# A change to a kernel

A Trainium2 kernel in raw Bass. Each change is traced through the code before it is run; then its result is given, and at the end why.

## The inputs

The reference program's inputs, by name, type and shape:

~~~text
x: float32 [6250, 64]
src: int32 [206250]
dst: int32 [206250]
edge_attr_16: float32 [206250, 16]
edge_attr_64: float32 [206250, 64]
L0_gnn_W_edge: float32 [64, 16]
L0_gnn_b_edge: float32 [64]
L0_gnn_W1: float32 [64, 64]
L0_gnn_b1: float32 [64]
L0_gnn_gamma: float32 [64]
L0_gnn_beta: float32 [64]
L0_gnn_W2: float32 [64, 64]
L0_gnn_b2: float32 [64]
L1_gnn_M_W: float32 [64, 128]
L1_gnn_M_b: float32 [64]
L1_gnn_U_W: float32 [64, 128]
L1_gnn_U_b: float32 [64]
~~~

## The kernel

This version passes the check below. Parts that the changes do not touch are left out, as marked.

~~~python
from contextlib import ExitStack
import numpy as np
import concourse.bass as bass
from concourse import mybir
F32 = mybir.dt.float32
BF16 = mybir.dt.bfloat16
I32 = mybir.dt.int32
ALU = mybir.AluOpType
ACT = mybir.ActivationFunctionType
AX_X = mybir.AxisListType.X
N = 6250
D = 64
# ... lines 13 to 15 left out
NODE_P = 125
NODE_COLS = N // NODE_P
P = 128
BATCH = 31
TILES = 1612
BATCHES = TILES // BATCH
TURNS = BATCHES // 2
WINDOW = 128
CAP = 128
# ... lines 25 to 27 left out
HALF_ROW = ROW // 2
CHUNK = 4
CHUNKS = [(t, min(CHUNK, BATCH - t)) for t in range(0, BATCH, CHUNK)]
QUARTER = 2 * CHUNK
QUARTERS = [(t, min(QUARTER, BATCH - t)) for t in range(0, BATCH, QUARTER)]
HALF = 4
HALVES = [(j, min(HALF, NODE_COLS - j)) for j in range(0, NODE_COLS, HALF)]
UNIT = 2 * HALF
UNITS = [(j, min(UNIT, NODE_COLS - j)) for j in range(0, NODE_COLS, UNIT)]
NH = len(HALVES)
NU = len(UNITS)
# ... lines 39 to 43 left out
PASS_WINDOW = 512
PASSES = -(-N // PASS_WINDOW)
ACC_COLS = PASSES * PASS_WINDOW
# ... lines 47 to 60 left out
for _name, _width in (("identity", P), ("iota", WINDOW), ("ones", P), ("w_edge", D), ("b_edge", D), ("b2", D), ("m_b", D), ("w1_twice", 2 * D),
                      ("w2_twice", 2 * D), ("m_node_twice", 2 * D), ("m_edge", D), ("u_node_twice", 2 * D), ("u_sum", D),
# ... lines 63 to 65 left out
class DenseSems:
    def __init__(self, sem, layer):
        def own(what):
            return sem(f"{what}_l{layer}")
        self.e_landed = [own(f"e_landed_s{s}") for s in range(2)]
# ... lines 71 to 76 stand in the diff
        self.relu_done = own("relu_done")
        self.dst_matched = own("dst_matched")
        self.scattered = own("scattered")
# ... lines 80 to 85 stand in the diff
            return sem(f"general_{what}")
        self.acc_landed = own("acc_landed")
        self.batch_landed = own("batch_landed")
        self.rows_landed = own("rows_landed")
        self.gathers_begun = own("gathers_begun")
        self.projected = own("projected")
        self.added = own("added")
        self.relu_done = own("relu_done")
        self.dst_set = own("dst_set")
        self.dst_matched = own("dst_matched")
        self.scattered = own("scattered")
        self.window_copied = own("window_copied")
        self.weighting_begun = own("weighting_begun")
        self.weighted = own("weighted")
        self.accumulated = own("accumulated")
def evacuated(m, c):
    return m * 16 + (2 * c + 6)
def halves(m, i):
# ... lines 104 to 111 stand in the diff
    acc_kept = [nc.dram_tensor(f"acc_kept_l{layer}", (D, N), F32, kind="Internal").ap() for layer in range(2)]
    store = nc.dram_tensor("edge_store", (BATCHES * GROUP_ROWS, ROW), F32, kind="Internal").ap()
    store_groups = store.rearrange("(g r) c -> g r c", r=GROUP_ROWS)
    with ExitStack() as ctx:
        def sb(name, shape, dt=F32):
            return ctx.enter_context(nc.sbuf_tensor(name, shape, dt))
# ... lines 118 to 124 left out
        ident_b = sb("ident_b", [P, P], BF16)
        lower_b = sb("lower_b", [P, P], BF16)
        iota_p = sb("iota_p", [P, 2])
        first_row = sb("first_row", [P, BATCHES])
        minus_base = sb("minus_base", [P, BATCHES])
        marks = sb("marks", [P, TILES, 2])
        column = sb("column", [P, TILES])
        acc = sb("acc", [D, ACC_COLS])
# ... lines 133 to 139 stand in the diff
        col_match = sb("col_match", [P, BATCH, NODE_COLS], BF16)
        counted = sb("counted", [P, BATCH + 1, RANK_COLS])
        equal = sb("equal", [P, 480], BF16)
# ... lines 143 to 146 left out
        rank_top = sb("rank_top", [P, BATCHES])
# ... lines 148 to 156 left out
        base_int = sb("base_int", [1, BATCHES], I32)
# ... lines 158 to 168 left out
        arena = sb("arena", [P, 2 * e_cols + 2 * turned_cols])
        attr_cols = 4 * QUARTER * P
        side = sb("side", [P, attr_cols + len(CHUNKS) * CHUNK * ROW])
        def cols(region, at, n, rows_n=P):
            return region[0:rows_n, at:at + n]
# ... lines 174 to 181 left out
        at = 2 * nodes_cols + turned_cols
        idx_all = cols(arena, at, TILES).bitcast(I32)
        dst_all = cols(arena, at + TILES, TILES).bitcast(I32)
        attr_buf = cols(side, 0, attr_cols, KD).rearrange("k (s e) -> k s e", s=len(QUARTERS))
        stage = cols(side, attr_cols, len(CHUNKS) * CHUNK * ROW).rearrange("p (c t r) -> p c t r", t=CHUNK, r=ROW)
        edge = [cols(arena, s * e_cols, e_cols).rearrange("p (j r) -> p j r", r=HALF_ROW) for s in range(2)]
        at = 2 * e_cols
        dst_match = cols(arena, at, 2 * UNIT * WINDOW).rearrange("p (s t w) -> p s t w", s=2, w=WINDOW)
        at += 2 * UNIT * WINDOW
# ... lines 191 to 196 stand in the diff
        dst_match_g = cols(arena, BATCH * (P + 2 * D), PASS_WINDOW)
        window_g = cols(arena, BATCH * (P + 2 * D) + PASS_WINDOW, PASS_WINDOW, D)
        rows_g = cols(side, 0, BATCH * D)
        ps_b = [ps(f"ps_b{s}", [P, 512]) for s in range(2)]
        ps_r = [ps(f"ps_r{s}", [P, 512]) for s in range(2)]
        ps_p = [ps(f"ps_p{s}", [P, 512]) for s in range(2)]
        ps_w = ps("ps_w", [P, 512])
        ps_c = ps("ps_c", [P, 512])
# ... lines 205 to 210 stand in the diff
        par_landed = sem("par_landed")
        w_zeroed = sem("w_zeroed")
# ... lines 213 to 242 left out
        sp_released = sem("sp_released")
# ... lines 244 to 279 left out
        dense_sems = [DenseSems(sem, layer) for layer in range(2)]
# ... lines 281 to 284 left out
        def if_general(eng, general):
            eng.wait_ge(windows_ready, 1)
            more = eng.value_load(flag_int[0:1, 0:1], min_val=0, max_val=1)
# ... lines 288 to 294 left out
        def _(sp):
            def load_attr(m, quarter):
                t, nt = QUARTERS[quarter]
# ... lines 298 to 301 left out
            def next_attr(m):
                for quarter in range(len(QUARTERS)):
                    sp.wait_ge(projected, (m - 1) * len(CHUNKS) + (2 * quarter + 2))
                    sp.sem_inc(sp_released, 1)
                    load_attr(m, quarter)
            def fill(m, s):
                to = store_groups[bass.ds(m, 1), 0:CAP * NODE_COLS, :].rearrange("a (p r) c -> p (a r c)", p=P)
# ... lines 309 to 311 left out
            def load_edges(layer, m, s):
                at = layer * D
                sp.dma_start(edge[s], store_groups[bass.ds(m, 1), 0:CAP * NODE_COLS, at:at + HALF_ROW]
                             .rearrange("a (p j) c -> p (a j) c", j=NODE_COLS)).then_inc(dense_sems[layer].e_landed[s], 16)
            def group_landed(m):
                for c, (t, nt) in enumerate(CHUNKS):
                    sp.wait_ge(landed[c], m * 16 * nt + 16 * nt)
                    sp.sem_inc(sp_released, 1)
            def store_nodes(layer):
# ... lines 321 to 323 left out
                    sp.dma_start(rows_of[:, j:j + m, :], sq[layer][:, j:j + m, :]).then_inc(table_stored[layer], 16)
                sp.wait_ge(started[layer], 2 * len(START_GROUPS))
# ... lines 326 to 332 stand in the diff
                    sp.wait_ge(e.accumulated, (b + first) * PASSES + 1)
                    sp.sem_inc(sp_released, 1)
                    sp.dma_start(slot_idx[:, 0, :], idx[:, bass.ds(b * BATCH, BATCH)]).then_inc(e.batch_landed, 16)
                    sp.dma_start(dst_b[:, :], dst[:, bass.ds(b * BATCH, BATCH)]).then_inc(e.batch_landed, 16)
                    sp.dma_start(attr_g[0:EDGE_DIM[layer], :], attrs[layer][bass.ds(b, 1)].rearrange("a d e -> (a d) e"))\
                        .then_inc(e.batch_landed, 16)
                sp.wait_ge(e.accumulated, (first + BATCHES) * PASSES + 1)
# ... lines 340 to 356 left out
            sp.wait_ge(split_done[0], NG)
            sp.wait_ge(table_stored[0], 16 * NG)
# ... lines 359 to 391 stand in the diff
            sp.wait_ge(table_stored[1], 16 * NG)
            for g, (j, m) in enumerate(GROUPS):
# ... lines 394 to 397 left out
        def _(pool):
# ... lines 399 to 401 left out
            pool.memset(acc[:, N:ACC_COLS], 0.0).then_inc(margin_set, 1)
            pool.wait_ge(stage_set, 1)
            pool.wait_ge(margin_set, 1)
            def scatter(m, s, chunks):
                for c in chunks:
                    t, nt = CHUNKS[c]
                    for i in range(nt):
                        pool.indirect_dma_start(
                            out=store, in_=stage[:, c, i, :], in_offset=None,
                            out_offset=bass.IndirectOffsetOnAxis(ap=slot_idx[:, s, t + i:t + i + 1], axis=0),
                        ).then_inc(landed[c], 16)
            with pool.Fori(0, TURNS) as n:
                for s in range(2):
# ... lines 415 to 418 left out
                    pool.sem_inc(scatters_begun, 1)
                    scatter(m, s, range(0, 4))
                    pool.wait_ge(evacuated_n, evacuated(m, 7))
                    pool.sem_inc(scatters_begun, 1)
                    scatter(m, s, range(4, 8))
            def general(layer):
                e, first = e_general, layer * BATCHES
                with pool.Fori(0, BATCHES) as b:
                    pool.wait_ge(e.batch_landed, (b + first) * 48 + 48)
                    pool.sem_inc(e.gathers_begun, 1)
                    for t in range(BATCH):
                        pool.indirect_dma_start(
                            out=rows_g[:, t * D:(t + 1) * D], out_offset=None, in_=table[layer],
                            in_offset=bass.IndirectOffsetOnAxis(ap=slot_idx[:, 0, t:t + 1], axis=0),
# ... lines 433 to 438 left out
                                   ALU.subtract).then_inc(centred[1], 1)
            if_general(pool, lambda: general(1))
# ... lines 441 to 447 stand in the diff
            act.wait_ge(w_zeroed, 1)
            act.dma_start(w_both[0:EDGE_DIM[0], 0:D], params[0:EDGE_DIM[0], PARAMS["w_edge"]]).then_inc(w_landed, 16)
# ... lines 450 to 457 left out
            def root(layer, g):
                j, m = GROUPS[g]
                act.wait_ge(var_done[layer], g + 1)
                act.activation(ln_std[:, j:j + m], ln_var[:, j:j + m], ACT.Sqrt,
                               bias=prm("eps", NODE_P), scale=1.0 / D).then_inc(std_done[layer], 1)
            def copy_turned(layer, g):
                j, m = GROUPS[g]
                act.wait_ge(turned[layer], g + 1)
                act.activation(hT[layer][:, j // 2:(j + m) // 2, :],
                               ps_b[g % 2][:, 0:512].rearrange("f (q p) -> f q p", p=P)[:, 0:m // 2, 0:NODE_P],
                               ACT.Copy).then_inc(turn_copied[layer], 1)
            def high(layer, g):
                j, m = GROUPS[g]
                act.wait_ge(rows_ready[layer], g + 1)
                act.activation(tab[:, j:j + m, 0, :], sq[layer][:, j:j + m, :], ACT.Copy).then_inc(high_done[layer], 1)
            def middle(layer, g):
                j, m = GROUPS[g]
                act.wait_ge(rest_done[layer], g + 1)
                act.activation(tab[:, j:j + m, 1, :], part[:, g % 2, 0:m, :], ACT.Copy).then_inc(middle_done[layer], 1)
# ... lines 477 to 485 left out
            def evacuate(m, s, c, first=False):
                t, nt = CHUNKS[c]
                act.wait_ge(projected, m * len(CHUNKS) + (c + 1))
                if not first:
                    act.wait_ge(landed[c], m * 16 * nt)
                act.activation(stage[:, c, 0:nt, :].rearrange("p t (l r) -> p t l r", l=2)[:, :, :, 0:D],
                               ps_p[(s + 1 + c) % 2][:, 0:nt * P].rearrange("p (t l d) -> p t l d", l=2, d=D),
# ... lines 493 to 515 stand in the diff
                    act.wait_ge(e.added, (b + first) * 4 + 4)
                    act.activation(msg_g, pre_g, ACT.Relu).then_inc(e.relu_done, 1)
                    with act.Fori(0, PASSES) as q:
                        act.wait_ge(e.scattered, ((b + first) * PASSES + q) * BATCH + (BATCH + 1))
                        act.activation(window_g, ps_w[0:D, 0:PASS_WINDOW], ACT.Copy).then_inc(e.window_copied, 1)
# ... lines 521 to 534 left out
                copy_turned(0, g)
            start_acc(0)
# ... lines 537 to 547 stand in the diff
            act.wait_ge(bn_v, 5)
            for step in range(-1, NG + 4):
# ... lines 550 to 562 left out
                    high(1, step - 3)
                if step >= 4:
# ... lines 565 to 573 stand in the diff
            def turn(layer, g):
                j, m = GROUPS[g]
# ... lines 576 to 578 left out
                for i in range(m // 2):
                    last = pe.transpose(ps_b[g % 2][:, i * P:i * P + NODE_P],
                                        xc[layer][:, j + 2 * i:j + 2 * i + 2, :].rearrange("p h d -> p (h d)"),
                                        prm("identity", NODE_P)[:, 0:NODE_P])
                last.then_inc(turned[layer], 1)
            def node_rows(to, features, weights, g):
                j, m = GROUPS[g]
                for i in range(m // 2):
                    last = pe.matmul(to[0:NODE_P, 2 * i * D:2 * (i + 1) * D], features[:, j // 2 + i, :],
# ... lines 588 to 596 left out
            def prefix(m, s):
                pe.wait_ge(col_matched, m + 1)
                pe.wait_ge(evacuated_n, evacuated(m, 6) - 16)
                for t in range(BATCH):
                    last = pe.matmul(ps_p[s][:, 0:NODE_COLS], lower_b[:, :], col_match[:, t, :],
                                     start=(t == 0), stop=(t == BATCH - 1))
                last.then_inc(prefixed, 1)
            def project(m, s, c):
                t, nt = CHUNKS[c]
# ... lines 606 to 610 left out
                for i in range(nt):
                    e = (c % 2 * CHUNK + i) * P
# ... lines 613 to 672 stand in the diff
                with pe.Fori(0, BATCHES) as b:
                    pe.wait_ge(e.batch_landed, (b + first) * 48 + 48)
                    for t in range(BATCH):
                        last = pe.matmul((ps_b + ps_r)[t // 8][:, t % 8 * D:(t % 8 + 1) * D], attr_g[0:kd, t * P:(t + 1) * P],
                                         weights, start=True, stop=True)
                    last.then_inc(e.projected, 1)
                    pe.wait_ge(e.relu_done, (b + first) + 1)
                    pe.sem_inc(e.weighting_begun, 1)
                    with pe.Fori(0, PASSES) as q:
                        pe.wait_ge(e.window_copied, (b + first) * PASSES + q + 1)
                        for t in range(BATCH):
                            pe.wait_ge(e.dst_matched, ((b + first) * PASSES + q) * BATCH + (t + 1))
                            pe.matmul(ps_w[0:D, 0:PASS_WINDOW], msg_g[:, t * D:(t + 1) * D], dst_match_g,
                                      start=(t == 0), stop=(t == BATCH - 1)).then_inc(e.scattered, 1)
                        pe.wait_ge(e.window_copied, (b + first) * PASSES + q + 2)
                        pe.wait_ge(e.accumulated, (b + first) * PASSES + q + 1)
                        pe.sem_inc(e.weighting_begun, 1)
                        pe.matmul(ps_p[0][0:D, 0:PASS_WINDOW], prm(("w1_twice", "u_sum")[layer], D)[:, 0:D], window_g,
                                  start=True, stop=True).then_inc(e.weighted, 1)
            for d in dense_sems:
                pe.sem_inc(d.scattered, 2)
                pe.sem_inc(d.weighted, 2)
            pe.sem_inc(e_general.scattered, 1)
            pe.wait_ge(par_landed, 16)
            pe.matmul(ps_w[:, 0:1], prm("iota", 1), prm("ones", 1)[:, 0:1], start=True, stop=True).then_inc(iota_turned, 1)
# ... lines 698 to 710 left out
            for i in range(2):
                last = pe.transpose(ps_w[0:BATCHES, P * i:P * i + P], ext[:, i, :], prm("identity"))
            last.then_inc(range_t, 1)
            pe.wait_ge(range_v, 5)
            for i in range(2):
                last = pe.transpose(ps_w[0:1, 256 + P * i:256 + P * i + BATCHES], lohi[0:BATCHES, 2 * i:2 * i + 1],
                                    prm("identity", BATCHES)[:, 0:BATCHES])
            last.then_inc(range_t, 1)
            pe.wait_ge(range_v, 9)
            pe.matmul(ps_w[:, 0:BATCHES], prm("ones", 1), base_row[:, :], start=True, stop=True)\
                .then_inc(range_t, 1)
            for c in range(4, len(CHUNKS)):
# ... lines 723 to 736 stand in the diff
                if step >= 2:
                    turn(1, step - 2)
                if step + 1 < NG:
# ... lines 740 to 743 left out
                    node_rows(ps_r[g % 2], zh, "w2_twice", g).then_inc(w2_done, 1)
# ... lines 745 to 748 left out
                        pe.wait_ge(rows_ready[1], g - 1)
                    node_rows(ps_p[g % 2], hT[1], "m_node_twice", g).then_inc(table_mm, 1)
# ... lines 751 to 759 stand in the diff
                if g >= 2:
                    pe.wait_ge(result_ready, g - 1)
                for i in range(m):
                    last = pe.transpose(ps_r[g % 2][0:NODE_P, i * D:(i + 1) * D], acc_nodes[:, j + i, :],
                                        prm("identity", D)[:, 0:D])
                last.then_inc(u_turned, 1)
        @block.vector
# ... lines 767 to 772 stand in the diff
                j, m = GROUPS[g]
                dve.tensor_reduce(ln_sum[:, j:j + m], xs[:, j:j + m, :], AX_X, ALU.add).then_inc(summed[layer], 1)
# ... lines 775 to 782 left out
            def variance(layer, g):
                j, m = GROUPS[g]
                dve.wait_ge(squared[layer], g + 1)
                dve.tensor_reduce(ln_var[:, j:j + m], sq[layer][:, j:j + m, :], AX_X, ALU.add).then_inc(var_done[layer], 1)
# ... lines 787 to 804 left out
            def mark(at, n, first):
# ... lines 806 to 808 left out
                dve.wait_ge(mark_step, first + 1)
                dve.tensor_scalar(marks[:, where, 0], column[:, where], -0.5 * (NODE_COLS - 1), 1.0 / NODE_COLS, ALU.add, ALU.mult)\
                    .then_inc(mark_step, 1)
                dve.wait_ge(mark_step, first + 3)
                dve.tensor_scalar(marks[:, where, 0], marks[:, where, 0], ROUND, None, ALU.add).then_inc(mark_step, 1)
                dve.wait_ge(mark_step, first + 4)
# ... lines 815 to 830 left out
            def rank_in_row(m, s):
                dve.wait_ge(rank_step, m * 13 + 2)
                at = 0
                for v, size in enumerate(LEVELS):
# ... lines 835 to 837 left out
                    to = counted[:, :, NODE_COLS + v].rearrange("p (b h t) -> p b h t", h=2, t=size)[:, :, 1, :]
# ... lines 839 to 846 left out
                at = 0
                dve.wait_ge(rank_step, m * 13 + 7)
                for v, size in enumerate(LEVELS[:-1]):
                    blocks = (BATCH + 1) // (2 * size)
                    to = counted[:, :, NODE_COLS + v].rearrange("p (b h t) -> p b h t", h=2, t=size)[:, :, 1, :]
# ... lines 852 to 854 left out
            def slots(m, s):
# ... lines 856 to 860 left out
                dve.tensor_reduce(rank[:, :], counted[:, 0:BATCH, :], AX_X, ALU.add).then_inc(rank_step, 1)
                dve.wait_ge(rank_step, m * 13 + 12)
                dve.tensor_scalar(slot_f[:, :], rank[:, :], float(CAP), float(NODE_COLS), ALU.min, ALU.mult).then_inc(rank_step, 1)
                dve.tensor_reduce(rank_top[:, bass.ds(m, 1)], rank[:, :], AX_X, ALU.max).then_inc(rank_top_set, 1)
                dve.wait_ge(rank_step, m * 13 + 13)
                dve.scalar_tensor_tensor(out=slot_idx[:, s, :], in0=slot_f[:, :], scalar=first_row[:, bass.ds(m, 1)],
                                         in1=col_loc[:, 0:BATCH], op0=ALU.add, op1=ALU.add).then_inc(slots_ready, 1)
            def window_starts():
# ... lines 869 to 879 left out
                dve.tensor_reduce(flags[:, 0:1], ps_w[0:1, 256 + P:256 + P + BATCHES], AX_X, ALU.max).then_inc(range_v, 1)
                dve.wait_ge(range_v, 6)
                dve.tensor_scalar(flags[:, 1:2], flags[:, 0:1], float(WINDOW), None, ALU.is_lt).then_inc(range_v, 1)
                dve.tensor_scalar(flags[:, 2:3], flags[:, 0:1], float(WINDOW), None, ALU.is_ge).then_inc(range_v, 1)
# ... lines 884 to 887 left out
                dve.tensor_copy(base_int[:, :], base_row[:, :]).then_inc(windows_set, 1)
                dve.wait_ge(range_t, 3)
                dve.tensor_scalar(minus_base[:, :], ps_w[:, 0:BATCHES], -1.0, None, ALU.mult).then_inc(bases_set, 1)
                dve.wait_ge(windows_set, 1)
            def general_needed():
# ... lines 893 to 895 left out
                dve.tensor_scalar(flags[:, 4:5], flags[:, 3:4], float(CAP), None, ALU.is_ge).then_inc(late_v, 1)
                dve.wait_ge(late_v, 3)
# ... lines 898 to 936 stand in the diff
                with dve.Fori(0, BATCHES) as b:
                    dve.wait_ge(e.batch_landed, (b + first) * 48 + 48)
                    for i in range(4):
                        dve.tensor_copy(dst_parts[:, :, i], dst_b[:, :]).then_inc(e.dst_set, 1)
                    dve.wait_ge(e.dst_set, (b + first) * (8 + PASSES) + 4)
                    for i in range(4):
                        dve.tensor_scalar(dst_parts[:, :, i], dst_parts[:, :, i], -float(P * i), None, ALU.add).then_inc(e.dst_set, 1)
                    dve.wait_ge(e.rows_landed, (b + first) * 16 * BATCH + 16 * BATCH)
                    dve.wait_ge(e.projected, (b + first) + 1)
                    for i in range(4):
                        w = min(512, BATCH * D - i * 512)
                        dve.tensor_tensor(pre_g[:, i * 512:i * 512 + w], (ps_b + ps_r)[i][:, 0:w],
                                          rows_g[:, i * 512:i * 512 + w], ALU.add).then_inc(e.added, 1)
                    with dve.Fori(0, PASSES) as q:
                        dve.wait_ge(e.dst_set, (b + first) * (8 + PASSES) + q + 8)
                        for t in range(BATCH):
                            dve.wait_ge(e.scattered, ((b + first) * PASSES + q) * BATCH + (t + 1))
# ... lines 954 to 959 stand in the diff
                        dve.wait_ge(e.accumulated, (b + first) * PASSES + q + 1)
                        dve.tensor_tensor(acc[:, bass.ds(q * PASS_WINDOW, PASS_WINDOW)], acc[:, bass.ds(q * PASS_WINDOW, PASS_WINDOW)],
                                          ps_p[0][0:D, 0:PASS_WINDOW], ALU.add).then_inc(e.accumulated, 1)
# ... lines 963 to 965 left out
            dve.memset(ps_c[:, WINDOW:WINDOW + 64], -1.0).then_inc(counted_set, 1)
            dve.wait_ge(par_landed, 16)
            dve.tensor_copy(iota, prm("iota")).then_inc(consts_set, 1)
            dve.tensor_scalar(first_row[:, :], prm("iota")[:, 0:BATCHES], float(GROUP_ROWS), -1.0, ALU.mult, ALU.add)\
                .then_inc(consts_set, 1)
            dve.tensor_copy(ident_b[:, :], prm("identity")).then_inc(consts_set, 1)
            dve.wait_ge(iota_turned, 1)
            dve.tensor_copy(iota_p[:, 0:1], ps_w[:, 0:1]).then_inc(consts_set, 1)
            dve.tensor_scalar(iota_p[:, 1:2], ps_w[:, 0:1], 1.0, None, ALU.add).then_inc(consts_set, 1)
            dve.wait_ge(consts_set, 5)
            dve.tensor_scalar(lower_b[:, :], prm("iota"), iota_p[:, 0:1], None, ALU.is_gt).then_inc(consts_set, 1)
# ... lines 977 to 979 left out
            dve.sem_inc(marks_set, 1)
# ... lines 981 to 987 left out
            dve.tensor_scalar(late[:, 1:2], marks[:, TILES - 1, 1:2], float(N), FAR, ALU.is_ge, ALU.mult).then_inc(mark_step, 1)
            dve.wait_ge(mark_step, 15)
            dve.tensor_tensor(column[:, TILES - 1:TILES], column[:, TILES - 1:TILES], late[:, 1:2], ALU.add).then_inc(mark_step, 1)
            dve.wait_ge(mark_step, 16)
            dve.sem_inc(marks_set, 1)
# ... lines 993 to 1013 left out
            dve.tensor_tensor(xs[:, :, :], xs[:, :, :],
                              prm("b2", NODE_P).unsqueeze(1).broadcast_to([NODE_P, NODE_COLS, D]), ALU.add)\
                .then_inc(b2_added, 1)
# ... lines 1017 to 1030 stand in the diff
            for c, (a, w) in enumerate(STAT_CHUNKS):
                dve.bn_stats(bn[:, c, :], acc[:, a:a + w]).then_inc(bn_stat, 1)
            dve.wait_ge(bn_stat, len(STAT_CHUNKS))
# ... lines 1034 to 1037 left out
            dve.tensor_tensor(bn_t[:, 2:3], bn_t[:, 1:2], prm("gamma", D), ALU.mult).then_inc(bn_v, 1)
# ... lines 1039 to 1041 left out
            dve.tensor_tensor(bn_t[:, 4:5], prm("beta", D), bn_t[:, 3:4], ALU.subtract).then_inc(bn_v, 1)
            for step in range(NG + 4):
                if step < NG:
# ... lines 1045 to 1047 left out
                    dve.tensor_tensor(xs[:, j:j + m, :], xs[:, j:j + m, :],
                                      ps_r[step % 2][0:NODE_P, 0:m * D].rearrange("p (j d) -> p j d", d=D),
                                      ALU.add).then_inc(x1_done, 1)
# ... lines 1051 to 1056 left out
                if 2 <= step < NG + 2:
# ... lines 1058 to 1060 left out
                    dve.tensor_tensor(sq[1][:, j:j + m, :],
                                      ps_p[g % 2][0:NODE_P, 0:m * D].rearrange("p (j d) -> p j d", d=D),
                                      prm("m_b", NODE_P).unsqueeze(1).broadcast_to([NODE_P, m, D]), ALU.add)\
# ... lines 1064 to 1066 left out
                if 3 <= step < NG + 3:
                    rest(1, step - 3)
                if 1 <= step < NG:
# ... lines 1070 to 1078 stand in the diff
                dve.wait_ge(u_turned, g + 1)
                dve.scalar_tensor_tensor(out=xc[1][:, j:j + m, :],
                                         in0=ps_r[g % 2][0:NODE_P, 0:m * D].rearrange("p (j d) -> p j d", d=D),
                                         scalar=0.0, in1=xs[:, j:j + m, :], op0=ALU.max, op1=ALU.add)\
# ... lines 1083 to 1097 left out
        both = np.zeros((2 * D, 2 * D), np.float32)
# ... lines 1099 to 1138 left out
~~~

## The check

Each version is built for the chip and then run in the instruction-level simulator with its race detector on. The run must end, and the outputs must be finite and agree with the reference within bounds. A version can fail by a data race, a semaphore race, a deadlock, NaN or inf, wrong values, a read of memory that it has not written, or a refusal by the build. The simulator fills memory that was never written with NaN and refuses most reads of bytes that still belong to an earlier tile. The race detector takes semaphore waits and drains, with what follows from them, as order. Queue order serves between TensorE's matmuls and transposes, except in the row-tile case below; on another engine it does not order a compute instruction's write after an earlier compute instruction's read, whatever the distance. It also counts as data races, when nothing orders them, two engines on one PSUM bank and 32-partition quadrant, reads included; two matmuls from different row tiles of one tiling mode into one bank and quadrant; and two Pool instructions in which different Q7 cores both read or both write the same 16 partitions, the cores being counted from each operand's start partition. A wait on an engine's compute instruction covers its earlier compute instructions. Most reads of SBUF or PSUM bytes last written under another tensor's name are refused, padding included.

## Change 1, to the kernel above

~~~diff
--- before.py
+++ after.py
@@ -71,6 +71,7 @@
         self.e_free = [own(f"e_free_s{s}") for s in range(2)]
         self.meta_done = own("meta_done")
         self.bcast_done = own("bcast_done")
+        self.copied = own("copied")
         self.src_matched = own("src_matched")
         self.gathered = own("gathered")
         self.rows_used = own("rows_used")
@@ -80,6 +81,7 @@
         self.window_copied = own("window_copied")
         self.weighting_begun = own("weighting_begun")
         self.weighted = own("weighted")
+        self.accumulated = own("accumulated")
 class GeneralSems:
     def __init__(self, sem):
         def own(what):
@@ -104,8 +106,6 @@
     return m * NH + (i + 1)
 def units(m, u):
     return m * NU + (u + 1)
-def row_uses(m, u):
-    return m * (NU + 1) + (u + 3)
 def build(nc, x, idx, dst, attr0, attr1, params, out):
     attrs = (attr0, attr1)
     table = [nc.dram_tensor(f"node_table_l{layer}", (N, D), F32, kind="Internal").ap() for layer in range(2)]
@@ -133,7 +133,6 @@
         xs = sb("xs", [NODE_P, NODE_COLS, D])
         tab = sb("tab", [NODE_P, NODE_COLS, 3, D], BF16)
         part = sb("part", [NODE_P, 2, GROUP, D])
-        src_match = sb("src_match", [P, 2, HALF * P], BF16)
         marks_b = sb("marks_b", [P, 2, NODE_COLS], BF16)
         dst_rel = sb("dst_rel", [P, 2, NODE_COLS])
         window = sb("window", [D, 2, WINDOW])
@@ -191,6 +190,10 @@
         pre = cols(arena, at, 2 * UNIT * D).rearrange("p (s t d) -> p s t d", s=2, d=D)
         at += 2 * UNIT * D
         msg = cols(arena, at, 2 * UNIT * D).rearrange("p (s t d) -> p s t d", s=2, d=D)
+        at += 2 * UNIT * D
+        spread_src = cols(arena, at, UNIT * P).bitcast(BF16).rearrange("p (s h e) -> p s h e", s=2, h=2)
+        at += UNIT * P
+        src_match = cols(arena, at, UNIT * P).bitcast(BF16).rearrange("p (s h e) -> p s h e", s=2, h=2)
         attr_g = cols(arena, 0, BATCH * P, D)
         pre_g = cols(arena, BATCH * P, BATCH * D)
         msg_g = cols(arena, BATCH * (P + D), BATCH * D)
@@ -205,6 +208,7 @@
         acc_pairs = acc[:, 0:N].rearrange("f (p q h) -> f h q p", h=2, q=COL_PAIRS)
         acc_nodes = acc[:, 0:N].rearrange("f (p j) -> f j p", j=NODE_COLS)
         iota = ps_c[:, 0:WINDOW]
+        ps_post = ps_c[0:D, 2 * WINDOW:3 * WINDOW]
         col_ps = [ps_c[:, WINDOW + s * 32:WINDOW + (s + 1) * 32] for s in range(2)]
         def prm(name, rows_n=P):
             return par[0:rows_n, PARAMS[name]]
@@ -326,7 +330,7 @@
                 sp.dma_start(acc_kept[layer], acc[:, 0:N]).then_inc(acc_stored[layer], 16)
             def general(layer):
                 e, d, first = e_general, dense_sems[layer], layer * BATCHES
-                sp.wait_ge(d.rows_used, row_uses(BATCHES - 1, NU))
+                sp.wait_ge(d.accumulated, BATCHES + 1)
                 sp.wait_ge(acc_stored[layer], 16)
                 sp.dma_start(acc[:, 0:N], acc_kept[layer]).then_inc(e.acc_landed, 16)
                 with sp.Fori(0, BATCHES) as b:
@@ -359,33 +363,33 @@
             sp.wait_ge(marks_set, 2)
             group_landed(0)
             load_edges(0, 0, 0)
+            def next_edges(m, s):
+                group_landed(m + 1)
+                sp.wait_ge(dense_sems[0].rows_used, m * NU + 2)
+                sp.sem_inc(sp_released, 1)
+                load_edges(0, m + 1, 1 - s)
             def step(n, s):
                 m = n * 2 + s
                 next_attr(m + 3)
+                next_edges(m, s)
                 sp.wait_ge(filled[1 - s], n * 16 + (16 if s == 0 else 32))
                 sp.sem_inc(sp_released, 1)
                 fill(m + 3, 1 - s)
-                group_landed(m + 1)
-                sp.wait_ge(dense_sems[0].rows_used, (m + 1) * (NU + 1) - NU)
-                sp.sem_inc(sp_released, 1)
-                load_edges(0, m + 1, 1 - s)
             with sp.Fori(0, TURNS - 2) as n:
                 for s in range(2):
                     step(n, s)
             step(TURNS - 2, 0)
-            for m in range(BATCHES - 2, BATCHES):
-                group_landed(m)
-                sp.wait_ge(dense_sems[0].rows_used, m * (NU + 1) - NU)
-                load_edges(0, m, m % 2)
+            for m in range(BATCHES - 3, BATCHES - 1):
+                next_edges(m, m % 2)
             if_general(sp, lambda: general(0))
-            sp.wait_ge(dense_sems[0].rows_used, row_uses(BATCHES - 1, NU))
+            sp.wait_ge(dense_sems[0].rows_used, BATCHES * NU + 2)
             for m in range(2):
                 load_edges(1, m, m)
             store_nodes(1)
             with sp.Fori(0, TURNS - 1) as n:
                 for s in range(2):
                     m = n * 2 + (s + 2)
-                    sp.wait_ge(dense_sems[1].rows_used, m * (NU + 1) - NU)
+                    sp.wait_ge(dense_sems[1].rows_used, (m - 1) * NU + 2)
                     sp.sem_inc(sp_released, 1)
                     load_edges(1, m, s)
             if_general(sp, lambda: general(1))
@@ -441,7 +445,9 @@
         @block.scalar
         def _(act):
             for d in dense_sems:
-                act.sem_inc(d.window_copied, 1)
+                act.sem_inc(d.copied, 2)
+                act.sem_inc(d.relu_done, 2)
+                act.sem_inc(d.window_copied, 2)
             act.sem_inc(e_general.window_copied, 1)
             act.sem_inc(evacuated_n, 4)
             act.dma_start(par[:, :], params).then_inc(par_landed, 16)
@@ -493,23 +499,46 @@
                                ACT.Copy).then_inc(evacuated_n, 1)
                 act.activation(stage[:, c, 0:nt, META:META + 2], marks[:, bass.ds(m * BATCH + t, nt), :], ACT.Copy)\
                     .then_inc(evacuated_n, 1)
-            def dense(layer, n, s, more=False):
-                d, m = dense_sems[layer], n * 2 + s
-                at = (1 - layer) * D
+            def read_meta(layer, n, s):
+                d, m, at = dense_sems[layer], n * 2 + s, (1 - layer) * D
                 act.wait_ge(d.e_landed[s], n * 16 + 16)
                 act.activation(marks_b[:, s, :], edge[s][:, :, at], ACT.Copy).then_inc(d.meta_done, 1)
                 act.activation(dst_rel[:, s, :], edge[s][:, :, at + 1], ACT.Identity, bias=minus_base[:, bass.ds(m, 1)])\
                     .then_inc(d.meta_done, 1)
+            def copy_spread(layer, n, s, i):
+                d, nt = dense_sems[layer], HALVES[i][1]
+                act.wait_ge(d.bcast_done, halves(n * 2 + s, i))
+                act.activation(spread_src[0:NODE_P, (s + i // 2) % 2, i % 2, 0:nt * P], ps_b[(s + i) % 2][0:NODE_P, 0:nt * P],
+                               ACT.Copy).then_inc(d.copied, 1)
+            def copy_window(layer, m, s):
+                d = dense_sems[layer]
+                act.wait_ge(d.scattered, units(m, NU - 1) + 2)
+                act.wait_ge(d.weighted, m + 1)
+                act.activation(window[:, s, :], ps_w[0:D, s * WINDOW:(s + 1) * WINDOW], ACT.Copy).then_inc(d.window_copied, 1)
+            def begin(layer):
+                read_meta(layer, 0, 0)
+                for i in range(2):
+                    copy_spread(layer, 0, 0, i)
+            def dense(layer, n, s, more=False, first=False, last=False):
+                d, m = dense_sems[layer], n * 2 + s
                 for u, (j, nt) in enumerate(UNITS):
                     slot = (s + u) % 2
-                    act.wait_ge(d.rows_used, row_uses(m, u))
+                    for i in range(2 * u + 2, min(2 * u + 4, NH)):
+                        copy_spread(layer, n, s, i)
+                    if u == NU - 1 and not last:
+                        read_meta(layer, n + s, 1 - s)
+                        for i in range(2):
+                            copy_spread(layer, n + s, 1 - s, i)
+                    act.wait_ge(d.rows_used, units(m, u) + 2)
+                    act.wait_ge(d.scattered, units(m, u))
                     act.activation(msg[:, slot, 0:nt, :], pre[:, slot, 0:nt, :], ACT.Relu).then_inc(d.relu_done, 1)
+                    if u == 2 and not first:
+                        copy_window(layer, m - 1, 1 - s)
                     if more and 2 <= u < 6:
                         evacuate(m + 2, s, 2 * u - 4)
                         evacuate(m + 2, s, 2 * u - 3)
-                act.wait_ge(d.scattered, units(m, NU - 1) + 2)
-                act.wait_ge(d.weighted, m + 1)
-                act.activation(window[:, s, :], ps_w[0:D, 0:WINDOW], ACT.Copy).then_inc(d.window_copied, 1)
+                if last:
+                    copy_window(layer, m, s)
             def general(layer):
                 e, first = e_general, layer * BATCHES
                 with act.Fori(0, BATCHES) as b:
@@ -537,11 +566,14 @@
             for c in range(len(CHUNKS)):
                 evacuate(1, 1, c)
             act.wait_ge(bases_set, 1)
-            with act.Fori(0, TURNS - 1) as n:
+            begin(0)
+            for s in range(2):
+                dense(0, 0, s, more=True, first=s == 0)
+            with act.Fori(1, TURNS - 1) as n:
                 for s in range(2):
                     dense(0, n, s, more=True)
             for s in range(2):
-                dense(0, TURNS - 1, s)
+                dense(0, TURNS - 1, s, last=s == 1)
             if_general(act, lambda: general(0))
             act.wait_ge(bn_v, 1)
             act.activation(bn_t[:, 0:1], bn_mv[:, 1:2], ACT.Sqrt, bias=prm("eps", D)).then_inc(bn_std, 1)
@@ -565,9 +597,14 @@
                     middle(1, step - 4)
             act.wait_ge(bn_h, 2 * NG)
             start_acc(1)
-            with act.Fori(0, TURNS) as n:
+            begin(1)
+            for s in range(2):
+                dense(1, 0, s, first=s == 0)
+            with act.Fori(1, TURNS - 1) as n:
                 for s in range(2):
                     dense(1, n, s)
+            for s in range(2):
+                dense(1, TURNS - 1, s, last=s == 1)
             if_general(act, lambda: general(1))
         @block.tensor
         def _(pe):
@@ -613,60 +650,76 @@
                     last = pe.matmul(ps_p[(s + 1 + c) % 2][:, i * P:(i + 1) * P], attr_buf[:, c // 2, e:e + P],
                                      w_both[:, :], start=True, stop=True)
                 last.then_inc(projected, 1)
-            def dense(layer, n, s, more=False):
-                d, m = dense_sems[layer], n * 2 + s
-                def spread_marks(i):
-                    j, nt = HALVES[i]
-                    if i == 0:
-                        pe.wait_ge(d.meta_done, m * 2 + 2)
-                    for t in range(nt):
-                        last = pe.matmul(ps_b[(s + i) % 2][0:NODE_P, t * P:(t + 1) * P],
-                                         marks_b[:, s, j + t:j + t + 1].broadcast_to([P, NODE_P]), ident_b[:, :],
-                                         start=True, stop=True)
-                    last.then_inc(d.bcast_done, 1)
-                def gather(i):
-                    j, nt = HALVES[i]
+            def spread_marks(layer, n, s, i):
+                d, m, (j, nt) = dense_sems[layer], n * 2 + s, HALVES[i]
+                if i == 0:
+                    pe.wait_ge(d.meta_done, m * 2 + 2)
+                pe.wait_ge(d.copied, halves(m, i))
+                for t in range(nt):
+                    last = pe.matmul(ps_b[(s + i) % 2][0:NODE_P, t * P:(t + 1) * P],
+                                     marks_b[:, s, j + t:j + t + 1].broadcast_to([P, NODE_P]), ident_b[:, :],
+                                     start=True, stop=True)
+                last.then_inc(d.bcast_done, 1)
+            def gather(layer, n, s, i):
+                d, m, (j, nt) = dense_sems[layer], n * 2 + s, HALVES[i]
+                u = i // 2
+                slot = (s + u) % 2
+                pe.wait_ge(d.src_matched, halves(m, i))
+                if i % 2 == 0:
+                    pe.wait_ge(d.rows_used, units(m, u))
+                for t in range(nt):
+                    to = (i % 2 * HALF + t) * D
+                    for k in range(3):
+                        last = pe.matmul(ps_r[slot][:, to:to + D], src_match[0:NODE_P, slot, i % 2, t * P:(t + 1) * P],
+                                         tab[:, j + t, k, :], start=(k == 0), stop=(k == 2))
+                if i % 2 == 1 or i == NH - 1:
+                    last.then_inc(d.gathered, 1)
+            def scatter(layer, m, s, u):
+                d, (j, nt) = dense_sems[layer], UNITS[u]
+                slot = (s + u) % 2
+                pe.wait_ge(d.relu_done, units(m, u) + 2)
+                pe.wait_ge(d.dst_matched, units(m, u))
+                if u == 0:
+                    pe.wait_ge(d.window_copied, m + 1)
+                for t in range(nt):
+                    last = pe.matmul(ps_w[0:D, s * WINDOW:(s + 1) * WINDOW], msg[:, slot, t, :], dst_match[:, slot, t, :],
+                                     start=(u == 0 and t == 0), stop=(u == NU - 1 and t == nt - 1))
+                last.then_inc(d.scattered, 1)
+            def weight(layer, m, s):
+                d = dense_sems[layer]
+                pe.wait_ge(d.window_copied, m + 3)
+                pe.wait_ge(d.accumulated, m + 1)
+                pe.sem_inc(d.weighting_begun, 1)
+                pe.matmul(ps_post, prm(("w1_twice", "u_sum")[layer], D)[:, 0:D], window[:, s, :],
+                          start=True, stop=True).then_inc(d.weighted, 1)
+            def begin(layer):
+                for i in range(2):
+                    spread_marks(layer, 0, 0, i)
+            def dense(layer, n, s, more=False, first=False, last=False):
+                m = n * 2 + s
+                for i in range(NH):
                     u = i // 2
-                    pe.wait_ge(d.src_matched, halves(m, i))
-                    if i % 2 == 0:
-                        pe.wait_ge(d.rows_used, row_uses(m, u) - 2)
-                    for t in range(nt):
-                        to = (i % 2 * HALF + t) * D
-                        for k in range(3):
-                            last = pe.matmul(ps_r[u % 2][:, to:to + D], src_match[0:NODE_P, (s + i) % 2, t * P:(t + 1) * P],
-                                             tab[:, j + t, k, :], start=(k == 0), stop=(k == 2))
-                    if i % 2 == 1 or i == NH - 1:
-                        last.then_inc(d.gathered, 1)
-                def scatter(u):
-                    j, nt = UNITS[u]
-                    slot = (s + u) % 2
-                    pe.wait_ge(d.relu_done, units(m, u))
-                    pe.wait_ge(d.dst_matched, units(m, u))
-                    if u == 0:
-                        pe.wait_ge(d.window_copied, m + 1)
-                    for t in range(nt):
-                        last = pe.matmul(ps_w[0:D, 0:WINDOW], msg[:, slot, t, :], dst_match[:, slot, t, :],
-                                         start=(u == 0 and t == 0), stop=(u == NU - 1 and t == nt - 1))
-                    last.then_inc(d.scattered, 1)
-                spread_marks(0)
-                spread_marks(1)
-                for i in range(NH):
-                    gather(i)
+                    gather(layer, n, s, i)
                     if i + 2 < NH:
-                        spread_marks(i + 2)
+                        spread_marks(layer, n, s, i + 2)
                     if more and i == 4:
                         prefix(m + 2, s)
                     if more and i >= 5:
                         project(m + 2, s, i - 5)
-                    if i % 2 == 1 and i >= 3:
-                        scatter(i // 2 - 1)
-                scatter(NU - 2)
-                scatter(NU - 1)
-                pe.wait_ge(d.window_copied, m + 2)
-                pe.wait_ge(d.rows_used, row_uses(m, NU) - 2)
-                pe.sem_inc(d.weighting_begun, 1)
-                pe.matmul(ps_r[1][0:D, 0:WINDOW], prm(("w1_twice", "u_sum")[layer], D)[:, 0:D], window[:, s, :],
-                          start=True, stop=True).then_inc(d.weighted, 1)
+                    if i == NH - 1 and not last:
+                        for k in range(2):
+                            spread_marks(layer, n + s, 1 - s, k)
+                    if i % 2 == 1 or i == NH - 1:
+                        if u >= 2:
+                            scatter(layer, m, s, u - 2)
+                        elif not first:
+                            scatter(layer, m - 1, 1 - s, NU - 2 + u)
+                    if u == 3 and i % 2 == 1 and not first:
+                        weight(layer, m - 1, 1 - s)
+                if last:
+                    for u in range(NU - 2, NU):
+                        scatter(layer, m, s, u)
+                    weight(layer, m, s)
             def general(layer):
                 e, kd, first = e_general, EDGE_DIM[layer], layer * BATCHES
                 weights = prm(("w_edge", "m_edge")[layer], kd)
@@ -723,14 +776,17 @@
                 project(1, 1, c)
             pe.wait_ge(bases_set, 1)
             pe.wait_ge(split_done[0], NG)
-            with pe.Fori(0, TURNS - 1) as n:
+            begin(0)
+            for s in range(2):
+                dense(0, 0, s, more=True, first=s == 0)
+            with pe.Fori(1, TURNS - 1) as n:
                 for s in range(2):
                     dense(0, n, s, more=True)
             pe.wait_ge(late_v, 1)
             pe.wait_ge(evacuated_n, evacuated(BATCHES - 1, 7))
             pe.transpose(ps_p[0][0:1, 0:P], late[:, 0:1], prm("identity")).then_inc(late_t, 1)
             for s in range(2):
-                dense(0, TURNS - 1, s)
+                dense(0, TURNS - 1, s, last=s == 1)
             if_general(pe, lambda: general(0))
             pe.wait_ge(sums_done[0], 1)
             for step in range(-1, NG + 2):
@@ -751,9 +807,14 @@
             pe.wait_ge(x1_done, NG)
             start_acc(1)
             pe.wait_ge(split_done[1], NG)
-            with pe.Fori(0, TURNS) as n:
+            begin(1)
+            for s in range(2):
+                dense(1, 0, s, first=s == 0)
+            with pe.Fori(1, TURNS - 1) as n:
                 for s in range(2):
                     dense(1, n, s)
+            for s in range(2):
+                dense(1, TURNS - 1, s, last=s == 1)
             if_general(pe, lambda: general(1))
             pe.wait_ge(sums_done[1], 1)
             for g, (j, m) in enumerate(GROUPS):
@@ -767,6 +828,7 @@
         def _(dve):
             for d in dense_sems:
                 dve.sem_inc(d.rows_used, 2)
+                dve.sem_inc(d.accumulated, 1)
             dve.sem_inc(e_general.accumulated, 1)
             dve.sem_inc(slots_ready, 1)
             def mean(layer, g):
@@ -898,39 +960,52 @@
                 dve.tensor_tensor(flags[:, 5:6], flags[:, 4:5], flags[:, 2:3], ALU.max).then_inc(late_v, 1)
                 dve.wait_ge(late_v, 4)
                 dve.tensor_copy(flag_int[:, :], flags[:, 5:6]).then_inc(windows_ready, 1)
-            def dense(layer, n, s, more=False):
+            def match_src(layer, n, s, i):
+                d, nt = dense_sems[layer], HALVES[i][1]
+                slot = (s + i // 2) % 2
+                dve.wait_ge(d.copied, halves(n * 2 + s, i) + 2)
+                dve.tensor_scalar(src_match[0:NODE_P, slot, i % 2, 0:nt * P], spread_src[0:NODE_P, slot, i % 2, 0:nt * P],
+                                  iota_p[0:NODE_P, 1:2], None, ALU.is_equal).then_inc(d.src_matched, 1)
+            def accumulate(layer, m):
+                d = dense_sems[layer]
+                start = dve.value_load(base_int[0:1, bass.ds(m, 1)], min_val=0, max_val=N)
+                dve.wait_ge(d.weighted, m + 3)
+                dve.wait_ge(d.accumulated, m + 1)
+                dve.tensor_tensor(acc[:, bass.ds(start, WINDOW)], acc[:, bass.ds(start, WINDOW)],
+                                  ps_post, ALU.add).then_inc(d.accumulated, 1)
+            def begin(layer):
+                for i in range(2):
+                    match_src(layer, 0, 0, i)
+            def dense(layer, n, s, more=False, first=False, last=False):
                 d, m = dense_sems[layer], n * 2 + s
                 at = 2 * layer
-                def match_src(i):
-                    j, nt = HALVES[i]
-                    slot = (s + i) % 2
-                    dve.wait_ge(d.bcast_done, halves(m, i))
-                    dve.tensor_scalar(src_match[0:NODE_P, slot, 0:nt * P], ps_b[slot][0:NODE_P, 0:nt * P],
-                                      iota_p[0:NODE_P, 1:2], None, ALU.is_equal).then_inc(d.src_matched, 1)
                 for u, (j, nt) in enumerate(UNITS):
                     slot = (s + u) % 2
-                    match_src(2 * u)
-                    if 2 * u + 1 < NH:
-                        match_src(2 * u + 1)
+                    for i in range(2 * u + 2, min(2 * u + 4, NH)):
+                        match_src(layer, n, s, i)
+                    if u == NU - 1 and not last:
+                        for i in range(2):
+                            match_src(layer, n + s, 1 - s, i)
+                    if u == 0:
+                        dve.wait_ge(d.meta_done, m * 2 + 2)
+                    dve.wait_ge(d.gathered, units(m, u))
+                    dve.wait_ge(d.relu_done, units(m, u))
+                    dve.tensor_tensor(pre[:, slot, 0:nt, :], ps_r[slot][:, 0:nt * D].rearrange("p (t d) -> p t d", d=D),
+                                      edge[s][:, j:j + nt, at:at + D], ALU.add).then_inc(d.rows_used, 1)
                     dve.wait_ge(d.scattered, units(m, u))
-                    dve.wait_ge(d.meta_done, m * 2 + 2)
                     dve.tensor_tensor(dst_match[:, slot, 0:nt, :], iota.unsqueeze(1).broadcast_to([P, nt, WINDOW]),
                                       dst_rel[:, s, j:j + nt].unsqueeze(2).broadcast_to([P, nt, WINDOW]), ALU.is_equal)\
                         .then_inc(d.dst_matched, 1)
-                    dve.wait_ge(d.gathered, units(m, u))
-                    dve.tensor_tensor(pre[:, slot, 0:nt, :], ps_r[u % 2][:, 0:nt * D].rearrange("p (t d) -> p t d", d=D),
-                                      edge[s][:, j:j + nt, at:at + D], ALU.add).then_inc(d.rows_used, 1)
                     if more and u == 0:
                         match_columns(m + 2, s)
                     if more and u == 1:
                         rank_in_row(m + 2, s)
                     if more and u == 2:
                         slots(m + 2, s)
-                start = dve.value_load(base_int[0:1, bass.ds(m, 1)], min_val=0, max_val=N)
-                dve.wait_ge(d.rows_used, row_uses(m, NU - 1))
-                dve.wait_ge(d.weighted, m + 3)
-                dve.tensor_tensor(acc[:, bass.ds(start, WINDOW)], acc[:, bass.ds(start, WINDOW)],
-                                  ps_r[1][0:D, 0:WINDOW], ALU.add).then_inc(d.rows_used, 1)
+                    if u == 4 and not first:
+                        accumulate(layer, m - 1)
+                if last:
+                    accumulate(layer, m)
             def general(layer):
                 e, first = e_general, layer * BATCHES
                 dve.wait_ge(e.acc_landed, layer * 16 + 16)
@@ -954,6 +1029,7 @@
                             dve.tensor_tensor(dst_match_g.rearrange("p (s w) -> p s w", w=P), iota.unsqueeze(1).broadcast_to([P, 4, P]),
                                               dst_parts[:, t, :].unsqueeze(2).broadcast_to([P, 4, P]), ALU.is_equal)\
                                 .then_inc(e.dst_matched, 1)
+                        dve.wait_ge(e.dst_matched, ((b + first) * PASSES + q) * BATCH + BATCH)
                         dve.tensor_scalar(dst_parts[:, :, :], dst_parts[:, :, :], -float(PASS_WINDOW), None, ALU.add)\
                             .then_inc(e.dst_set, 1)
                         dve.wait_ge(e.weighted, (b + first) * PASSES + q + 1)
@@ -1017,14 +1093,17 @@
             dve.wait_ge(started[0], 2 * len(START_GROUPS))
             dve.wait_ge(acc_stored[0], 16)
             dve.wait_ge(margin_set, 1)
-            with dve.Fori(0, TURNS - 1) as n:
+            begin(0)
+            for s in range(2):
+                dense(0, 0, s, more=True, first=s == 0)
+            with dve.Fori(1, TURNS - 1) as n:
                 for s in range(2):
                     dense(0, n, s, more=True)
             dve.wait_ge(rank_top_set, BATCHES)
             dve.tensor_reduce(late[:, 0:1], rank_top[:, :], AX_X, ALU.max).then_inc(late_v, 1)
             general_needed()
             for s in range(2):
-                dense(0, TURNS - 1, s)
+                dense(0, TURNS - 1, s, last=s == 1)
             if_general(dve, lambda: general(0))
             dve.drain().then_inc(sums_done[0], 1)
             dve.wait_ge(sums_done[0], 1)
@@ -1070,9 +1149,14 @@
                     norm(1, step - 1)
             dve.wait_ge(started[1], 2 * len(START_GROUPS))
             dve.wait_ge(acc_stored[1], 16)
-            with dve.Fori(0, TURNS) as n:
+            begin(1)
+            for s in range(2):
+                dense(1, 0, s, first=s == 0)
+            with dve.Fori(1, TURNS - 1) as n:
                 for s in range(2):
                     dense(1, n, s)
+            for s in range(2):
+                dense(1, TURNS - 1, s, last=s == 1)
             if_general(dve, lambda: general(1))
             dve.drain().then_inc(sums_done[1], 1)
             for g, (j, m) in enumerate(GROUPS):
~~~

### Trace

1. Hunks in order:
- New semaphores `copied` and `accumulated`; `row_uses` goes.
- `src_match` moves from its own tensor into `arena`, beside a new `spread_src`.
- `ps_post = ps_c[0:D, 256:384]` takes over from `ps_r[1]`.
- SP: `next_edges`, with waits at `m * NU + 2`.
- ACT: seeds copied 2, relu_done 2, window_copied 2; `read_meta`, `copy_spread`, `copy_window`; `dense` is skewed across batches.
- PE: `spread_marks`, `gather`, `scatter`, `weight` with the same skew; the window is `ps_w[0:D, s*128:(s+1)*128]`.
- DVE: seeds accumulated 1; `match_src` reads `spread_src`; `accumulate` at u == 4; one added `dst_matched` wait in general.
- Loops are peeled: first batches, middle, last.

2. Constants: NODE_COLS 50, so NH = 13 and NU = 7; BATCHES 52, TURNS 26. Both 13 and 7 are odd, so `(s + i) % 2` and `(s + u) % 2` alternate across batch boundaries. Peeled loops cover n = 0, 1..24, 25.

3. Arena operands. Behind the edges: dst_match 2048, pre 1024, msg 1024, spread_src 1024, src_match 1024, total 6144 words. A region of 1024 words is 2048 bf16, which is 2 x 2 x 512, matching the rearrange. The definition of `turned_cols` is left out, so the total cannot be formed from printed lines.

4. ps_b and spread_src. With G = m*13+i, `copy_spread` leaves copied at G+3. `spread_marks` waits for G+1, the copy two halves earlier, which frees the bank. `match_src` waits for G+3, its own copy. Can the copy overwrite a spread_src slot still being read? bcast_done for G follows a gather that waited on src_matched for G-2 or later, and the slot's previous reader is at G-3 or earlier. Ordered.

5. ps_r, pre and msg. With U = m*7+u, pre leaves rows_used at U+3. Gather waits for U+1, the previous reader of that bank. Relu waits for U+3 and for scattered >= U+1, meaning scatter U-2. DVE's pre waits relu_done >= U+1, relu U-2 by the seed of 2. All exact. dst_rel[1-s] rewritten by `read_meta` at u = 6: ACT has already waited on pre(m,5), which covers the older dst_match(m-1,6) on DVE.

6. SP: reload of edge[1-s] for m+1 waits rows_used >= m*7+2, meaning pre(m-1,6) is complete (2+(m-1)*7+7). ACT's metadata read of that slot came before it through meta_done. Closed.

7. Deadlock by hand for m = 1. PE i = 1: scatter(0,5) needs relu(0,5), done in the previous batch. i = 3: scatter(0,6). i = 5: scatter(1,0) needs window_copied >= 2, which the seed gives. i = 7: scatter(1,1), then weight(0) needs window_copied 3, produced by ACT after relu(1,2). That relu needs pre(1,2), gathered at i = 5, and scattered for (1,0), also at i = 5. None depends on weight(0), so no cycle appears.

8. ps_w is now shared by two windows in one bank: columns 0:128 and 128:256, partitions 0:64. Is ACT's `copy_window(m-1)` kept apart from PE's scatter of batch m? ACT at m = 1, u = 2 runs `act.wait_ge(d.scattered, units(m, NU - 1) + 2)` for batch 0: value 9, scatter(0,6). It has also waited, before relu(1,2), for scattered >= units(1,2) = 10, scatter(1,0). PE then issues scatter(1,1) at i = 7, incrementing to 11. Its waits are relu_done >= 11 (relu(1,1)) and dst_matched >= 9. Neither covers copy_window(0), which ACT issues after relu(1,2). ACT does not wait for scatter(1,1) either. So a PE write at columns 128:256 and an ACT read at columns 0:128 in the same bank and quadrants 0 and 1 are unordered. The PSUM page of the Trainium skill says collisions go by bank and quadrant, whatever the columns.

9. Could other waits of PE before scatter(1,1) cover the copy? Gather(6) waits src_matched for half 6 and rows_used 2+7+2 = 11, pre(1,1). Gather(7) waits src_matched for half 7, whose copy_spread is in ACT's u = 2 block ahead of relu(1,2). `spread_marks(9)` waits copied for half 7, likewise earlier. The part of `project` left out could hold a wait on evacuation; project(m+2, s, 2) at i = 7 precedes scatter(1,1). ACT issues evacuate(m+2, s, 0) after copy_window, so a hidden wait on it might cover the copy while `more` is true. Layer 1 has `more=False`, with neither project nor evacuate, so there the pair stays open for certain.

10. ps_post lies in ps_c, the bank of `iota`, which every dst_match reads on 128 partitions through DVE. Weight(0) at i = 7 of m = 1 writes partitions 0:64 there. Does dst_match(1,3) come after it or before it? DVE waits gathered for (1,3), incremented by gather(7); relu_done for (1,1); scattered >= 11, from scatter(1,1). All three are issued ahead of weight(0). Its match_src(8) and (9) need bcast_done for 9, also issued earlier. In the other direction, weight waits window_copied 3, accumulated 1 and nothing about dst_match(1,3). DVE's read of ps_c and PE's write of ps_c are unordered. No project or evacuate wait on the ACT side can include dst_match(1,3), since that instruction sits behind pre(1,3) and gather(7). dst_match(1,4) is covered, since gathered for (1,4) follows weight. Before the diff this result went to ps_r[1], away from iota.

11. General path: the added wait on `BATCH` dst_matched increments only strengthens order.

12. Weighing: counts and slots agree, and no hang was found. Two bank conflicts remain: weight against the iota read in ps_c from batch 1 of layer 0, and window copy against scatter in ps_w, certain at least in layer 1. The ps_c one holds on every schedule as an absence of order, and is met long before any output comparison. The forecast is a data race reported on a PSUM bank.

Verdict before the run: it fails with a data race (chance of passing: 4 in 100).

### Result

The version failed with a data race.

~~~text
PsumBankConflict: PSUM bank conflict (core 0): DVE READ(ps_c) and the earlier PE WRITE(ps_c) both use PSUM bank 7, partitions 0-31, and nothing orders them: the earlier instruction is PE instruction #670 and engine DVE is only synchronized with PE instructions through #669.
Prior Instruction I-3546 :  PE Matmult out=[dt.float32@ps_c_set+256:[[512, 64], [1, 128]]] in=[dt.float32@window_set:[[256, 64], [1, 128]], dt.float32@par_set+640:[[1285, 64], [1, 64]]] start_tensor_calc=True stop_tensor_calc=True tile_size=(64, 64) tile_position=(0, 0)  update:S[weighted_l0]++1
Current Instruction I-8233 : DVE TensorTensor wait:S[scattered_l0]>=11 out=[dt.float32@arena_set+6600:[[12850, 128], [1, 1024]]] in=[dt.float32@ps_c_set:[[512, 128], [0, 8], [1, 128]], dt.float32@dst_rel_set+74:[[100, 128], [1, 8], [0, 128]]] op=AluOpType.is_equal  update:S[dst_matched_l0]++1
~~~

## Trying a fix

Step 10 found it: I-3546 is `weight` of batch 0 writing `ps_post`; I-8233, waiting `scattered_l0`>=11, is `dst_match(1,3)` reading `iota`, both in bank 7. The repair tried here orders DVE's uses on both sides of `weight`, and closes step 8's `ps_w` pair likewise.

~~~diff
--- before.py
+++ after.py
@@ -680,6 +680,6 @@
                 pe.wait_ge(d.relu_done, units(m, u) + 2)
                 pe.wait_ge(d.dst_matched, units(m, u))
-                if u == 0:
-                    pe.wait_ge(d.window_copied, m + 1)
+                if u < 2:
+                    pe.wait_ge(d.window_copied, m + 1 + u)
                 for t in range(nt):
                     last = pe.matmul(ps_w[0:D, s * WINDOW:(s + 1) * WINDOW], msg[:, slot, t, :], dst_match[:, slot, t, :],
@@ -715,5 +715,5 @@
                         elif not first:
                             scatter(layer, m - 1, 1 - s, NU - 2 + u)
-                    if u == 3 and i % 2 == 1 and not first:
+                    if i == 8 and not first:
                         weight(layer, m - 1, 1 - s)
                 if last:
@@ -994,4 +994,6 @@
                                       edge[s][:, j:j + nt, at:at + D], ALU.add).then_inc(d.rows_used, 1)
                     dve.wait_ge(d.scattered, units(m, u))
+                    if u == 3:
+                        dve.wait_ge(d.weighted, m + 2)
                     dve.tensor_tensor(dst_match[:, slot, 0:nt, :], iota.unsqueeze(1).broadcast_to([P, nt, WINDOW]),
                                       dst_rel[:, s, j:j + nt].unsqueeze(2).broadcast_to([P, nt, WINDOW]), ALU.is_equal)\
~~~

At i == 8, `gather` has waited for `match_src(8)`, which follows DVE's unit 2 work; `dst_match(m,3)` then waits for `weight(m-1)`, count m + 2. `scatter(m,1)` waits for `copy_window(m-1)`, also m + 2. Seeds of 2 serve batch 0. Neither `match_src(8)` nor `relu(m,2)` needs what is now held back, so no cycle appears. Left-out waits in `project` or a later hidden race are the remaining risk; passing is more likely than not. Chance of passing: 77 in 100.

The patched version passed the check.

The run confirms that the patched version builds, ends and passes the check; it was not run on a chip. The patch cures the fault, with both directions ordered in `ps_c`. It gives up overlap: `weight(m-1)` moves behind `gather(8)`, `dst_match(m,3)` waits for it, and `scatter(m,1)` waits for `copy_window(m-1)`. No run tested the `window_copied` hunk alone, so the need for it is argued, not proven.

## Why change 1 failed

The deciding rule is that two different engines may not use one PSUM bank and 32-partition quadrant without order, whatever the columns. It stands in the PSUM page of the Trainium skill and in the statement of the check. In the kernel before the change, the matmul that `weight` now holds wrote `ps_r[1]`, away from `iota`, after a `rows_used` wait. A chip is exposed too: an overlap of these accesses raises `PSUM_COLLISION` and can corrupt the read.

The trace in hindsight. The forecast of a data race on a PSUM bank was right, and step 10 decided it. Step 10 names only `dst_match(1,3)`. In layer 1, where `project` is not called, `dst_match(1,2)` was open against `weight(0)` as well, since `relu(1,2)` waits for `pre(1,2)`, which DVE issues before that match; moving `weight` to `i == 8` orders it. Step 9 touched left-out lines of `project`, and rested only on layer 1, where it is not called. The result leaves open the second conflict of steps 8 and 9, window copy against scatter(1,1) in `ps_w`: the run stopped at `ps_c`. In the patched version `scatter` at u == 1 waits for `window_copied` at m + 2, which is 3 for batch 1 and needs the copy of batch 0.

To carry over. When a result tile moves to another PSUM bank, list every engine that reads or writes any column of that bank in the same 32-partition quadrants, constants such as `iota` included, and find a wait for each direction.
